# A change to a kernel

A Trainium2 kernel in Tile. Each change is traced through the code before it is run; then its result is given, and at the end why.

## The inputs

From the reference program:

~~~python
kernel_name = 'mk_decoder_postln_d1_seqx_r4_461b4e'
~~~

The reference program's inputs, by name, type and shape:

~~~text
x: float32 [8, 256, 256]
ctx_1024: float32 [8, 256, 256]
L0_attn_diff: float32 [4, 256, 256]
L0_attn_h_in_proj_w: float32 [1024, 256]
L0_attn_h_conv_w: float32 [512, 4]
L0_attn_h_conv_b: float32 [512]
L0_attn_h_x_proj_w: float32 [48, 512]
L0_attn_h_dt_proj_w: float32 [512, 16]
L0_attn_h_dt_proj_b: float32 [512]
L0_attn_h_A_log: float32 [512, 16]
L0_attn_h_D_param: float32 [512]
L0_attn_h_out_proj_w: float32 [256, 512]
L0_attn_d_in_proj_w: float32 [1024, 256]
L0_attn_d_conv_w: float32 [512, 4]
L0_attn_d_conv_b: float32 [512]
L0_attn_d_x_proj_w: float32 [48, 512]
L0_attn_d_dt_proj_w: float32 [512, 16]
L0_attn_d_dt_proj_b: float32 [512]
L0_attn_d_A_log: float32 [512, 16]
L0_attn_d_D_param: float32 [512]
L0_attn_d_out_proj_w: float32 [256, 512]
L0_xattn_Wq: float32 [256, 256]
L0_xattn_bq: float32 [256]
L0_xattn_Wk: float32 [256, 256]
L0_xattn_bk: float32 [256]
L0_xattn_Wv: float32 [256, 256]
L0_xattn_bv: float32 [256]
L0_xattn_Wo: float32 [256, 256]
L0_xattn_bo: float32 [256]
L0_xattn_W1: float32 [256, 1024]
L0_xattn_b1: float32 [1024]
L0_xattn_W2: float32 [1024, 256]
L0_xattn_b2: float32 [256]
L0_xattn_ln1_g: float32 [256]
L0_xattn_ln1_b: float32 [256]
L0_xattn_ln2_g: float32 [256]
L0_xattn_ln2_b: float32 [256]
L0_ffn_router_w: float32 [160, 256]
L0_ffn_expert_bias: float32 [160]
L0_ffn_w_gate: float32 [160, 128, 256]
L0_ffn_w_down: float32 [160, 256, 128]
L0_ffn_w_gate_shared: float32 [128, 256]
L0_ffn_w_down_shared: float32 [256, 128]
~~~

## The kernel

This version passes the check below.

~~~python
from contextlib import ExitStack
import concourse.bass as bass
import concourse.tile as tile
from concourse import mybir
from concourse.bass_types import dram_disjoint_views
from concourse.masks import make_identity
from concourse._compat import with_exitstack
F32 = mybir.dt.float32
AF = mybir.ActivationFunctionType
ALU = mybir.AluOpType
AX = mybir.AxisListType
P = 128
B, S, D = 8, 256, 256
KD = D // P
TT = S // P
DI = 512
KI = DI // P
NS = 16
RK = 16
NTAP = 4
FF = 1024
KF = FF // P
NE = 160
TOPK = 8
ROUTED_SCALE = 2.5
EPS = 1e-5
NG = 4
LEAD = 3
NT = 512
T = B * S
NTT = T // P
NBLK = T * TOPK // P + NE
QB = -(-NBLK // P)
LANES = 8
USUAL = T * TOPK // P + NE // 2 + LANES
PER = T // P
BIG = float(1 << 20)
C_CONVW = 0
C_CONVB = C_CONVW + KI * NTAP
C_DTB = C_CONVB + KI
C_D = C_DTB + KI
C_ALOG = C_D + KI
C_BQ = C_ALOG + KI * NS
C_BK = C_BQ + KD
C_B1 = C_BK + KD
C_G1 = C_B1 + KF
C_H1 = C_G1 + KD
C_END = C_H1 + KD
R_BV, R_BO, R_B2, R_G1, R_H1, R_G2, R_H2 = (i * D for i in range(7))
R_EB = 7 * D
R_END = R_EB + NE
@with_exitstack
def decoder_layer(
    ctx: ExitStack,
    tc: tile.TileContext,
    x: bass.AP,
    x_t: bass.AP,
    cx: bass.AP,
    cx_t: bass.AP,
    in_w: bass.AP,
    xp_w: bass.AP,
    dt_w: bass.AP,
    out_w: bass.AP,
    attn_w: bass.AP,
    w1: bass.AP,
    w2: bass.AP,
    router: bass.AP,
    cols: bass.AP,
    rows: bass.AP,
    experts: bass.AP,
    shared: bass.AP,
    out: bass.AP,
):
    nc = tc.nc
    PSUM = bass.MemoryType.PSUM
    keep = ctx.enter_context(tc.tile_pool(name="keep", bufs=1))
    pools = {}
    small = ctx.enter_context(tc.tile_pool(name="small", bufs=4))
    dram = ctx.enter_context(tc.tile_pool(name="dram", bufs=1, space=bass.MemoryType.DRAM))
    ident = keep.tile([P, P], F32, name="ident")
    make_identity(nc, ident)
    eps = keep.tile([P, 1], F32, name="eps")
    nc.vector.memset(eps, EPS)
    x3_t = keep.tile([P, KD, B * S], F32, name="x3_t")
    x3_d = dram.tile([T, D], F32, name="x3_d")
    y_d = dram.tile([NBLK * P, D], F32, name="y_d")
    tab_d = dram.tile([NE * T, 1], F32, name="tab_d")
    tab_views = dram_disjoint_views(tab_d, NTT * TOPK)
    wts_all = keep.tile([P, NTT, TOPK], F32, name="wts_all")
    which_all = keep.tile([P, NTT, TOPK], F32, name="which_all")
    place_all = keep.tile([P, NTT, TOPK], F32, name="place_all")
    first_place = keep.tile([P, NE], F32, name="first_place")
    nc.gpsimd.iota(first_place, pattern=[[T, NE]], base=0, channel_multiplier=0, allow_small_or_imprecise_dtypes=True)
    so_far = keep.tile([P, NE], F32, name="so_far")
    nc.gpsimd.iota(so_far, pattern=[[T // P, NE]], base=0, channel_multiplier=0, allow_small_or_imprecise_dtypes=True)
    tiny = keep.tile([P, 1], F32, name="tiny")
    nc.vector.memset(tiny, 1e-9)
    expert_no = keep.tile([P, NE], F32, name="expert_no")
    nc.gpsimd.iota(expert_no, pattern=[[1, NE]], base=0, channel_multiplier=0, allow_small_or_imprecise_dtypes=True)
    pair_no = keep.tile([P, NTT, TOPK], F32, name="pair_no")
    nc.gpsimd.iota(
        pair_no, pattern=[[P * TOPK, NTT], [1, TOPK]], base=0, channel_multiplier=TOPK,
        allow_small_or_imprecise_dtypes=True,
    )
    ones = keep.tile([P, P], F32, name="ones")
    nc.vector.memset(ones, 1.0)
    before_me = keep.tile([P, P], F32, name="before_me")
    nc.gpsimd.affine_select(
        out=before_me, in_=ones, pattern=[[1, P]], compare_op=ALU.is_gt, fill=0.0, base=0, channel_multiplier=-1
    )
    def bank(name):
        return pools["ps"].tile([P, NT], F32, tag="ps", name=name)
    def exps():
        return nc.scalar.preload_act_table_set("natural_log_exp_and_others")
    def scaling(src, name):
        st = small.tile([P, TT, 6], F32, tag="st", name=f"st_{name}")
        mv = small.tile([P, TT, 2], F32, tag="mv", name=f"mv_{name}")
        rs = small.tile([P, TT], F32, tag="rs", name=f"rs_{name}")
        nm = small.tile([P, TT], F32, tag="nm", name=f"nm_{name}")
        nb = small.tile([P, TT], F32, tag="nb", name=f"nb_{name}")
        for c in range(TT):
            nc.vector.bn_stats(st[:, c, :], src[:, c, :])
        for c in range(TT):
            nc.vector.bn_aggr(mv[:, c, :], st[:, c, :])
        nc.scalar.activation(rs, mv[:, :, 1], AF.Ln, bias=eps)
        nc.scalar.activation(rs, rs, AF.Exp, scale=-0.5)
        nc.scalar.activation(nm, mv[:, :, 0], AF.Identity, scale=-1.0)
        for c in range(TT):
            nc.scalar.activation(nb[:, c : c + 1], nm[:, c : c + 1], AF.Identity, scale=rs[:, c : c + 1])
        return rs, nb
    def layernorm(dst, src, name):
        rs, nb = scaling(src, name)
        for c in range(TT):
            nc.scalar.activation(
                dst[:, c, :], src[:, c, :], AF.Identity, bias=nb[:, c : c + 1], scale=rs[:, c : c + 1]
            )
    def turned(src, name):
        pt = bank(f"pt_{name}").rearrange("p (k t) -> p k t", k=KD)
        for k in range(KD):
            for c in range(TT):
                nc.tensor.transpose(pt[:, k, c * P : (c + 1) * P], src[:, c, k * P : (k + 1) * P], ident)
        return pt
    def mid(row, n):
        return row[:, None, :].to_broadcast([P, n, row.shape[-1]])
    with ExitStack() as first:
        wts = first.enter_context(tc.tile_pool(name="wts", bufs=1))
        m1 = first.enter_context(tc.tile_pool(name="m1", bufs=1))
        m2 = first.enter_context(tc.tile_pool(name="m2", bufs=2))
        m3 = first.enter_context(tc.tile_pool(name="m3", bufs=3))
        m4 = first.enter_context(tc.tile_pool(name="m4", bufs=4))
        pools["ps"] = first.enter_context(tc.tile_pool(name="ps_front", bufs=2, space=PSUM))
        acc = first.enter_context(tc.tile_pool(name="acc_front", bufs=2, space=PSUM))
        held = first.enter_context(tc.tile_pool(name="held", bufs=1, space=PSUM))
        a1 = first.enter_context(tc.tile_pool(name="a1", bufs=1))
        a2 = first.enter_context(tc.tile_pool(name="a2", bufs=2))
        dr = first.enter_context(tc.tile_pool(name="dr", bufs=2, space=bass.MemoryType.DRAM))
        def weight(src, k, n, name):
            t = wts.tile([P, k, n], F32, name=name)
            nc.sync.dma_start(t, src.rearrange("(k p) n -> p k n", p=P))
            return t
        def load_x(b):
            xt = m2.tile([P, KD, S], F32, tag="xt", name=f"xt_{b}")
            nc.sync.dma_start(xt, x_t[:, b, :].rearrange("(k p) t -> p k t", p=P))
            return xt
        cv = wts.tile([P, C_END], F32, name="cv")
        nc.sync.dma_start(cv, cols)
        xt0 = load_x(0)
        in_sb = weight(in_w, KD, 2 * DI, "in_sb")
        xp_sb = weight(xp_w, KI, RK + 2 * NS, "xp_sb")
        dt_sb = wts.tile([RK, DI], F32, name="dt_sb")
        nc.sync.dma_start(dt_sb, dt_w)
        out_sb = weight(out_w, KI, D, "out_sb")
        rv = wts.tile([P, R_END], F32, name="rv")
        nc.sync.dma_start(rv, rows.partition_broadcast(P))
        wq, wk, wv, wo = (weight(attn_w[i], KD, D, f"attn_w{i}") for i in range(4))
        w1_sb = weight(w1, KD, FF, "w1_sb")
        w2_sb = weight(w2, KF, D, "w2_sb")
        rt_sb = weight(router, KD, NE, "rt_sb")
        none = wts.tile([P, D], F32, name="none")
        nc.gpsimd.memset(none, BIG)
        def fill():
            w = none.shape[-1]
            v = tab_d.rearrange("(i p n) o -> p i (n o)", p=P, n=w // 2)
            nc.sync.dma_start(v, none[:, None, : w // 2].to_broadcast([P, NE * T * 2 // (P * w), w // 2]))
            nc.sync.dma_start(
                y_d[USUAL * P :, :].rearrange("(p a n) d -> p a (n d)", p=P, n=w // D),
                none[:, None, :].to_broadcast([P, (NBLK - USUAL) * D // w, w]),
            )
        na = wts.tile([P, KI * NS], F32, name="na")
        exps()
        nc.scalar.activation(na, cv[:, C_ALOG : C_ALOG + KI * NS], AF.Exp)
        nc.vector.tensor_scalar_mul(na, na, -1.0)
        hb = rv[:, R_H1 : R_H1 + D]
        diag = wts.tile([P, KI, P], F32, name="diag")
        for k in range(KI):
            nc.vector.tensor_scalar_mul(diag[:, k, :], ident, cv[:, C_D + k : C_D + k + 1])
        decay = [held.tile([P, 2, S], F32, name=f"decay{j}") for j in range(KI // 2)]
        for t in decay:
            nc.vector.memset(t[:, :, 0:1], 0.0)
        states = held.tile([P, KI, S], F32, name="states")
        states_f = states.rearrange("p k t -> p (k t)")
        def head(b, xt, made):
            u = m1.tile([P, KI, S], F32, tag="u", name=f"u_{b}")
            sz = m2.tile([P, KI, S], F32, tag="sz", name=f"sz_{b}")
            def projected(j):
                pj = bank(f"pj_{b}_{j}").rearrange("p (e t) -> p e t", e=2)
                for e in range(2):
                    o = (2 * j + e) * P
                    for k in range(KD):
                        nc.tensor.matmul(
                            pj[:, e, :], in_sb[:, k, o : o + P], xt[:, k, :], start=(k == 0), stop=(k == KD - 1)
                        )
                return pj
            for j in range(KI // 2):
                pj = projected(j)
                yield
                for e in range(2):
                    k = 2 * j + e
                    nc.scalar.activation(
                        u[:, k, :], pj[:, e, :], AF.Identity, bias=cv[:, C_CONVB + k : C_CONVB + k + 1],
                        scale=cv[:, C_CONVW + (k + 1) * NTAP - 1 : C_CONVW + (k + 1) * NTAP],
                    )
                yield
                for e in range(2):
                    k = 2 * j + e
                    for i in range(NTAP - 1):
                        late = NTAP - 1 - i
                        nc.vector.scalar_tensor_tensor(
                            u[:, k, late:], pj[:, e, : S - late],
                            cv[:, C_CONVW + k * NTAP + i : C_CONVW + k * NTAP + i + 1], u[:, k, late:], ALU.mult, ALU.add,
                        )
                    if e == 0:
                        yield
            for j in range(KI // 2):
                pz = projected(KI // 2 + j)
                yield
                nc.scalar.copy(sz[:, 2 * j : 2 * j + 2, :], pz)
            nc.scalar.activation(u, u, AF.Silu)
            nc.scalar.activation(sz, sz, AF.Silu)
            exps()
            px = bank(f"px_{b}")
            for k in range(KI):
                nc.tensor.matmul(px[: RK + 2 * NS, :S], xp_sb[:, k, :], u[:, k, :], start=(k == 0), stop=(k == KI - 1))
            yield
            xd = m2.tile([RK + 2 * NS, S], F32, tag="xd", name=f"xd_{b}")
            nc.scalar.copy(xd, px[: RK + 2 * NS, :S])
            bc_d = dr.tile([2, NS, S], F32, tag="bc_d", name=f"bc_d_{b}")
            nc.sync.dma_start(bc_d.rearrange("a n t -> (a n) t"), xd[RK:, :])
            made["bc_d"] = bc_d
            v = m1.tile([P, KI, S], F32, tag="v", name=f"v_{b}")
            e = m1.tile([P, KI, S], F32, tag="e", name=f"e_{b}")
            delta = m2.tile([P, KI, S], F32, tag="delta", name=f"delta_{b}")
            for j in range(KI // 2):
                pd = bank(f"pd_{b}_{j}").rearrange("p (e t) -> p e t", e=2)
                for i in range(2):
                    k = 2 * j + i
                    nc.tensor.matmul(pd[:, i, :], dt_sb[:, k * P : (k + 1) * P], xd[:RK, :], start=True, stop=True)
                yield
                for i in range(2):
                    k = 2 * j + i
                    nc.scalar.activation(
                        v[:, k, :], pd[:, i, :], AF.Identity, bias=cv[:, C_DTB + k : C_DTB + k + 1]
                    )
            nc.scalar.activation(e, v, AF.Abs)
            yield
            nc.scalar.activation(e, e, AF.Exp, scale=-1.0)
            nc.scalar.activation(delta, e, AF.Identity, bias=ones[:, 0:1])
            yield
            nc.vector.scalar_tensor_tensor(e, delta, 1.0, e, ALU.subtract, ALU.subtract)
            nc.scalar.preload_act_table_set("natural_log")
            nc.scalar.activation(delta, delta, AF.Ln)
            exps()
            nc.gpsimd.tensor_sub(delta, delta, e)
            yield
            yield
            nc.vector.scalar_tensor_tensor(delta, v, 0.0, delta, ALU.max, ALU.add)
            du = m2.tile([P, KI, S], F32, tag="du", name=f"du_{b}")
            nc.gpsimd.tensor_mul(du, delta, u)
            made.update(u=u, sz=sz, delta=delta, du=du)
        def bc_load(b, i, n, bc_d):
            t = m2.tile([P, NG, S], F32, tag=f"bc{i}", name=f"bc{i}_{b}_{n}")
            nc.sync.dma_start(t, bc_d[i, n : n + NG, :].partition_broadcast(P))
            return t
        def product(b, n, made):
            if n % NG == 0:
                made["b_rows"] = bc_load(b, 0, n, made["bc_d"])
            g = m4.tile([P, KI, S], F32, tag="g", name=f"g_{b}_{n}")
            nc.gpsimd.tensor_mul(g, made["du"], mid(made["b_rows"][:, n % NG, :], KI))
            made[n] = g.rearrange("p k t -> p (k t)")
        def decays(b, n, made):
            for k in range(KI):
                nc.scalar.activation(
                    decay[k // 2][:, k % 2, 1:], made["delta"][:, k, 1:], AF.Exp,
                    scale=na[:, k * NS + n : k * NS + n + 1],
                )
        def scans(b, n, made):
            gf = made.pop(n)
            for j in range(KI // 2):
                part = slice(j * NT, (j + 1) * NT)
                nc.vector.tensor_tensor_scan(
                    states_f[:, part], decay[j].rearrange("p k t -> p (k t)"), gf[:, part], 0.0, ALU.mult, ALU.add
                )
        def output(b, n, made):
            if n % NG == 0:
                made["c_rows"] = bc_load(b, 1, n, made["bc_d"])
            h = m3.tile([P, KI, S], F32, tag="h", name=f"h_{b}_{n}")
            hf = h.rearrange("p k t -> p (k t)")
            nc.vector.tensor_mul(h, states, mid(made["c_rows"][:, n % NG, :], KI))
            if n == 0:
                made["ya"] = [acc.tile([P, NT], F32, tag="acc", name=f"ya_{b}_{j}") for j in range(KI // 2)]
            ya, u = made["ya"], made["u"]
            for j in range(KI // 2):
                nc.tensor.matmul(ya[j], ident, hf[:, j * NT : (j + 1) * NT], start=(n == 0), stop=(n == NS - 1))
            if n == 0:
                for k in range(KI):
                    nc.tensor.matmul(
                        ya[k // 2][:, (k % 2) * S : (k % 2 + 1) * S], diag[:, k, :], u[:, k, :],
                        start=False, stop=False,
                    )
        def rest(b, sz, ya):
            xn = a2.tile([P, TT, D], F32, tag="xn", name=f"xn_{b}")
            nc.sync.dma_start(xn, x[b].rearrange("(c p) d -> p c d", p=P))
            ct = a2.tile([P, KD, S], F32, tag="ct", name=f"ct_{b}")
            nc.sync.dma_start(ct, cx_t[:, b, :].rearrange("(k p) t -> p k t", p=P))
            cn = a2.tile([P, TT, D], F32, tag="cn", name=f"cn_{b}")
            nc.sync.dma_start(cn, cx[b].rearrange("(c p) d -> p c d", p=P))
            for j in range(KI // 2):
                g = sz[:, 2 * j : 2 * j + 2, :].rearrange("p k t -> p (k t)")
                nc.vector.tensor_mul(g, g, ya[j])
            yield
            po = bank(f"po_{b}").rearrange("p (c d) -> p c d", c=TT)
            for c in range(TT):
                for k in range(KI):
                    nc.tensor.matmul(
                        po[:, c, :], sz[:, k, c * P : (c + 1) * P], out_sb[:, k, :],
                        start=(k == 0), stop=(k == KI - 1),
                    )
            yield
            def projected(w, src, name):
                pp = bank(f"p{name}_{b}").rearrange("p (m t) -> p m t", m=KD)
                for m in range(KD):
                    for k in range(KD):
                        nc.tensor.matmul(
                            pp[:, m, :], w[:, k, m * P : (m + 1) * P], src[:, k, :], start=(k == 0), stop=(k == KD - 1)
                        )
                return pp
            def biased(pp, bias, name):
                dst = a1.tile([P, KD, S], F32, tag=name, name=f"{name}_{b}")
                for m in range(KD):
                    nc.scalar.activation(dst[:, m, :], pp[:, m, :], AF.Identity, bias=cv[:, bias + m : bias + m + 1])
                return dst
            pk = projected(wk, ct, "kt")
            yield
            nc.vector.tensor_add(xn, xn, po)
            kt = biased(pk, C_BK, "kt")
            x1 = a2.tile([P, TT, D], F32, tag="x1", name=f"x1_{b}")
            layernorm(x1, xn, f"x1_{b}")
            yield
            val = a1.tile([P, TT, D], F32, tag="val", name=f"val_{b}")
            pv = bank(f"pv_{b}").rearrange("p (c d) -> p c d", c=TT)
            for c in range(TT):
                for k in range(KD):
                    nc.tensor.matmul(
                        pv[:, c, :], ct[:, k, c * P : (c + 1) * P], wv[:, k, :], start=(k == 0), stop=(k == KD - 1)
                    )
            yield
            nc.vector.tensor_add(val, pv, mid(rv[:, R_BV : R_BV + D], TT))
            pt = turned(x1, f"x1_{b}")
            yield
            x1t = a1.tile([P, KD, S], F32, tag="x1t", name=f"x1t_{b}")
            nc.scalar.copy(x1t, pt)
            pq = projected(wq, x1t, "qt")
            yield
            qt = biased(pq, C_BQ, "qt")
            x2 = a1.tile([P, TT, D], F32, tag="x2", name=f"x2_{b}")
            nc.vector.scalar_tensor_tensor(x2, cn, 2.0, x1, ALU.mult, ALU.add)
            nc.gpsimd.tensor_add(x2, x2, mid(rv[:, R_BO : R_BO + D], TT))
            nc.gpsimd.tensor_add(x1, x1, mid(rv[:, R_H2 : R_H2 + D], TT))
            psc = bank(f"psc_{b}").rearrange("p (c t) -> p c t", c=TT)
            for c in range(TT):
                for k in range(KD):
                    nc.tensor.matmul(
                        psc[:, c, :], qt[:, k, c * P : (c + 1) * P], kt[:, k, :], start=(k == 0), stop=(k == KD - 1)
                    )
            yield
            yield
            scale = 1.0 / 16.0
            top = small.tile([P, TT], F32, tag="top", name=f"top_{b}")
            nc.vector.tensor_reduce(top, psc, AX.X, ALU.max)
            nc.scalar.activation(top, top, AF.Identity, scale=-scale)
            total = small.tile([P, TT], F32, tag="total", name=f"total_{b}")
            prob = a1.tile([P, TT, S], F32, tag="prob", name=f"prob_{b}")
            for c in range(TT):
                nc.scalar.activation(
                    prob[:, c, :], psc[:, c, :], AF.Exp, bias=top[:, c : c + 1], scale=scale,
                    accum_out=total[:, c : c + 1],
                )
            yield
            nc.vector.reciprocal(total, total)
            pt = turned(prob, f"prob_{b}")
            yield
            prob_t = a1.tile([P, TT, S], F32, tag="prob_t", name=f"prob_t_{b}")
            nc.scalar.copy(prob_t, pt)
            pat = bank(f"pat_{b}").rearrange("p (m t) -> p m t", m=KD)
            for m in range(KD):
                for c in range(TT):
                    nc.tensor.matmul(
                        pat[:, m, :], val[:, c, m * P : (m + 1) * P], prob_t[:, c, :],
                        start=(c == 0), stop=(c == TT - 1),
                    )
            yield
            at = a1.tile([P, KD, S], F32, tag="x1t", name=f"at_{b}")
            nc.scalar.copy(at, pat)
            pm = bank(f"pm_{b}").rearrange("p (c d) -> p c d", c=TT)
            for c in range(TT):
                for k in range(KD):
                    nc.tensor.matmul(
                        pm[:, c, :], at[:, k, c * P : (c + 1) * P], wo[:, k, :], start=(k == 0), stop=(k == KD - 1)
                    )
            yield
            yield
            for c in range(TT):
                nc.vector.scalar_tensor_tensor(
                    x2[:, c, :], pm[:, c, :], total[:, c : c + 1], x2[:, c, :], ALU.mult, ALU.add
                )
            layernorm(x2, x2, f"x2_{b}")
            yield
            yield
            pt = turned(x2, f"x2_{b}")
            yield
            x2t = a1.tile([P, KD, S], F32, tag="x2t", name=f"x2t_{b}")
            for k in range(KD):
                nc.scalar.activation(
                    x2t[:, k, :], pt[:, k, :], AF.Identity, bias=cv[:, C_H1 + k : C_H1 + k + 1],
                    scale=cv[:, C_G1 + k : C_G1 + k + 1],
                )
            nc.gpsimd.tensor_mul(x2, x2, mid(rv[:, R_G1 : R_G1 + D], TT))
            nc.gpsimd.tensor_add(x2, x2, mid(hb, TT))
            ht = a1.tile([P, KF, S], F32, tag="ht", name=f"ht_{b}")
            for j in range(KF // 2):
                ph = bank(f"ph_{b}_{j}").rearrange("p (e t) -> p e t", e=2)
                for i in range(2):
                    f = 2 * j + i
                    for k in range(KD):
                        nc.tensor.matmul(
                            ph[:, i, :], w1_sb[:, k, f * P : (f + 1) * P], x2t[:, k, :],
                            start=(k == 0), stop=(k == KD - 1),
                        )
                yield
                for i in range(2):
                    f = 2 * j + i
                    nc.scalar.activation(ht[:, f, :], ph[:, i, :], AF.Relu, bias=cv[:, C_B1 + f : C_B1 + f + 1])
            pf = bank(f"pf_{b}").rearrange("p (c d) -> p c d", c=TT)
            for c in range(TT):
                for f in range(KF):
                    nc.tensor.matmul(
                        pf[:, c, :], ht[:, f, c * P : (c + 1) * P], w2_sb[:, f, :], start=(f == 0), stop=(f == KF - 1)
                    )
                yield
            yield
            nc.vector.tensor_add(x2, x2, pf)
            layernorm(x2, x2, f"ff_{b}")
            yield
            nc.gpsimd.tensor_mul(x2, x2, mid(rv[:, R_G2 : R_G2 + D], TT))
            nc.gpsimd.tensor_add(x2, x2, x1)
            yield
            yield
            x3 = a1.tile([P, TT, D], F32, tag="x2t", name=f"x3_{b}")
            layernorm(x3, x2, f"x3_{b}")
            nc.sync.dma_start(x3_d[b * S : (b + 1) * S, :].rearrange("(c p) d -> p c d", p=P), x3)
            yield
            yield
            pt = turned(x3, f"x3_{b}")
            yield
            xt = x3_t[:, :, b * S : (b + 1) * S]
            nc.scalar.copy(xt, pt)
            pl = bank(f"pl_{b}")[:, : TT * NE].rearrange("p (c e) -> p c e", c=TT)
            for c in range(TT):
                for k in range(KD):
                    nc.tensor.matmul(
                        pl[:, c, :], xt[:, k, c * P : (c + 1) * P], rt_sb[:, k, :], start=(k == 0), stop=(k == KD - 1)
                    )
            yield
            pr = a1.tile([P, TT, NE], F32, tag="pr", name=f"pr_{b}")
            nc.vector.tensor_add(pr, pl, mid(rv[:, R_EB : R_EB + NE], TT))
            nc.scalar.activation(pr, pr, AF.Sigmoid)
            exps()
            yield
            yield
            chosen = a1.tile([P, TT, NE], F32, tag="chosen", name=f"chosen_{b}")
            best = small.tile([P, TT, TOPK], F32, tag="best", name=f"best_{b}")
            which = small.tile([P, TT, TOPK], mybir.dt.uint32, tag="which", name=f"which_{b}")
            whichf = small.tile([P, TT, TOPK], F32, tag="whichf", name=f"whichf_{b}")
            den = small.tile([P, TT], F32, tag="den", name=f"den_{b}")
            for c in range(TT):
                nc.vector.max(best[:, c, :], pr[:, c, :])
                nc.vector.match_replace(chosen[:, c, :], best[:, c, :], pr[:, c, :], -1.0)
            nc.scalar.activation(chosen, chosen, AF.Relu, scale=-1.0)
            for c in range(TT):
                nc.vector.max_index(which[:, c, :], best[:, c, :], pr[:, c, :])
            nc.gpsimd.tensor_copy(whichf, which)
            nc.vector.tensor_reduce(den, best, AX.X, ALU.add)
            nc.scalar.activation(den, den, AF.Identity, bias=tiny)
            yield
            pn = bank(f"pn_{b}")
            for c in range(TT):
                at = pn[:, c * NE : (c + 1) * NE]
                nc.tensor.matmul(at, before_me, chosen[:, c, :], start=True, stop=False)
                nc.tensor.matmul(at, ones, so_far, start=False, stop=True)
                nc.gpsimd.tensor_add(so_far, so_far, chosen[:, c, :])
            nc.vector.reciprocal(den, den)
            yield
            yield
            place = place_all[:, b * TT : (b + 1) * TT, :]
            placei = small.tile([P, TT, TOPK], mybir.dt.int32, tag="placei", name=f"placei_{b}")
            expert = small.tile([P, TT, TOPK], mybir.dt.int32, tag="expert", name=f"expert_{b}")
            for c in range(TT):
                at = pn[:, c * NE : (c + 1) * NE]
                key = a1.tile([P, NE], F32, tag="key", name=f"key_{b}_{c}")
                nc.vector.scalar_tensor_tensor(key, at, 1.0, chosen[:, c, :], ALU.add, ALU.mult)
                nc.vector.max(place[:, c, :], key)
            nc.vector.tensor_scalar_add(place, place, -1.0)
            nc.vector.tensor_copy(placei, place)
            nc.vector.tensor_single_scalar(expert, placei, T.bit_length() - 1, op=ALU.logical_shift_right)
            ordered = which_all[:, b * TT : (b + 1) * TT, :]
            nc.vector.tensor_copy(ordered, expert)
            scattered.append(scatter(b, placei))
            yield
            for c in range(TT):
                i = b * TT + c
                match = a1.tile([P, TOPK, TOPK], F32, tag="match", name=f"match_{b}_{c}")
                nc.vector.tensor_tensor(
                    match, ordered[:, c, :, None].to_broadcast([P, TOPK, TOPK]),
                    whichf[:, c, None, :].to_broadcast([P, TOPK, TOPK]), ALU.is_equal,
                )
                nc.vector.tensor_mul(match, match, best[:, c, None, :].to_broadcast([P, TOPK, TOPK]))
                nc.vector.tensor_reduce(wts_all[:, i, :], match, AX.X, ALU.add)
                nc.vector.tensor_scalar(
                    wts_all[:, i, :], wts_all[:, i, :], den[:, c : c + 1], ROUTED_SCALE, ALU.mult, ALU.mult
                )
        def scatter(b, placei):
            for c in range(TT):
                for j in range(TOPK):
                    i = b * TT + c
                    nc.gpsimd.indirect_dma_start(
                        out=tab_views[i * TOPK + j], out_offset=bass.IndirectOffsetOnAxis(ap=placei[:, c, j : j + 1], axis=0),
                        in_=pair_no[:, i, j : j + 1], in_offset=None,
                    )
                    if j % 2:
                        yield
        def go(stages):
            while stages:
                try:
                    return next(stages[0])
                except StopIteration:
                    stages.pop(0)
        rows_made = [{} for _ in range(B)]
        heads, rests, scattered = [], [], []
        E_ = mybir.EngineType
        with tc.manual_schedule(engines={E_.PE, E_.Activation, E_.DVE, E_.Pool}):
            for _ in head(0, xt0, rows_made[0]):
                pass
            nc.gpsimd.tensor_add(hb, hb, rv[:, R_B2 : R_B2 + D])
            steps = [(b, n) for b in range(B) for n in range(NS)]
            ahead = 0
            for i, (b, n) in enumerate(steps):
                made = rows_made[b]
                if n == 0:
                    if b + 1 < B:
                        heads.append(head(b + 1, load_x(b + 1), rows_made[b + 1]))
                    if b == 0:
                        product(0, 0, made)
                        ahead = 1
                        decays(0, 0, made)
                        fill()
                if n == NS - 2:
                    while heads:
                        go(heads)
                scans(b, n, made)
                while ahead < min(i + LEAD + 1, len(steps)) and "du" in rows_made[steps[ahead][0]]:
                    product(*steps[ahead], rows_made[steps[ahead][0]])
                    ahead += 1
                if i + 1 < len(steps):
                    decays(*steps[i + 1], rows_made[steps[i + 1][0]])
                if n == 0 and b > 0:
                    before = rows_made[b - 1]
                    rests.append(rest(b - 1, before["sz"], before["ya"]))
                    next(rests[-1])
                else:
                    go(rests)
                if n % 2 == 0:
                    go(heads)
                output(b, n, made)
                go(rests)
                go(heads)
                go(scattered)
                if len(rests) > 1:
                    go(rests)
            rests.append(rest(B - 1, made["sz"], made["ya"]))
            while rests:
                go(rests)
            while scattered:
                go(scattered)
    I32 = mybir.dt.int32
    blk = ctx.enter_context(tc.tile_pool(name="blk", bufs=1))
    pools["ps"] = ctx.enter_context(tc.tile_pool(name="ps", bufs=4, space=PSUM))
    acc = ctx.enter_context(tc.tile_pool(name="acc", bufs=4, space=PSUM))
    b2 = ctx.enter_context(tc.tile_pool(name="b2", bufs=2))
    b3 = ctx.enter_context(tc.tile_pool(name="b3", bufs=3))
    b4 = ctx.enter_context(tc.tile_pool(name="b4", bufs=4))
    sh = blk.tile([P, KD * P + D], F32, name="sh")
    nc.sync.dma_start(sh, shared)
    nblk = blk.tile([P, NE], F32, name="nblk")
    nblki = blk.tile([P, NE], I32, name="nblki")
    upto = blk.tile([P, NE], F32, name="upto")
    total = bank("total")[:, :NE]
    nc.tensor.matmul(total, ones, so_far, start=True, stop=True)
    nc.vector.tensor_sub(nblk, total, first_place)
    nc.vector.tensor_scalar_add(nblk, nblk, float(P - 1))
    nc.vector.tensor_copy(nblki, nblk)
    nc.vector.tensor_single_scalar(nblki, nblki, 7, op=ALU.logical_shift_right)
    nc.vector.tensor_copy(nblk, nblki)
    nc.vector.tensor_tensor_scan(upto, ones[:, 0:1].to_broadcast([P, NE]), nblk, 0.0, ALU.mult, ALU.add)
    moved = blk.tile([P, NE], F32, name="moved")
    nc.vector.tensor_sub(moved, upto, nblk)
    nc.vector.scalar_tensor_tensor(moved, moved, float(P), first_place, ALU.mult, ALU.subtract)
    slot = blk.tile([P, NTT, TOPK], F32, name="slot")
    sloti = blk.tile([P, NTT, TOPK], I32, name="sloti")
    turn = blk.tile([P, QB], I32, name="turn")
    nc.gpsimd.iota(turn, pattern=[[P, QB]], base=0, channel_multiplier=1)
    lanei = blk.tile([P, QB], I32, name="lanei")
    nc.vector.tensor_single_scalar(lanei, turn, LANES - 1, op=ALU.bitwise_and)
    nc.vector.tensor_single_scalar(turn, turn, LANES.bit_length() - 1, op=ALU.logical_shift_right)
    step = blk.tile([P, QB], F32, name="step")
    nc.vector.tensor_copy(step, turn)
    block_no = blk.tile([P, QB], F32, name="block_no")
    nc.vector.tensor_copy(block_no, lanei)
    leni = blk.tile([P, 1], I32, name="leni")
    lane_len = blk.tile([P, 1], F32, name="lane_len")
    nc.vector.tensor_scalar_add(lane_len, upto[:, NE - 1 : NE], float(LANES - 1))
    nc.vector.tensor_copy(leni, lane_len)
    nc.vector.tensor_single_scalar(leni, leni, LANES.bit_length() - 1, op=ALU.logical_shift_right)
    nc.vector.tensor_copy(lane_len, leni)
    lane_ends = blk.tile([P, LANES], F32, name="lane_ends")
    for i in range(LANES):
        nc.vector.tensor_scalar_mul(lane_ends[:, i : i + 1], lane_len, float(i + 1))
    nc.vector.scalar_tensor_tensor(
        block_no, block_no, lane_len, step, ALU.mult, ALU.add
    )
    past = blk.tile([P, QB], F32, name="past")
    nc.vector.tensor_scalar(past, step, lane_len, float(2 * NBLK), ALU.is_ge, ALU.mult)
    nc.vector.tensor_add(block_no, block_no, past)
    of_expert = blk.tile([P, QB], F32, name="of_expert")
    row = blk.tile([P, QB], F32, name="row")
    rowi = blk.tile([P, QB], I32, name="rowi")
    for q in range(QB):
        junk = b2.tile([P, NE], F32, tag="junk", name=f"bjunk_{q}")
        nc.vector.scalar_tensor_tensor(
            junk, upto, block_no[:, q : q + 1], nblk, ALU.is_le, ALU.mult, accum_out=row[:, q : q + 1]
        )
        junk = b2.tile([P, NE], F32, tag="junk", name=f"ejunk_{q}")
        nc.vector.tensor_scalar(
            junk, upto, block_no[:, q : q + 1], None, ALU.is_le, ALU.add, accum_out=of_expert[:, q : q + 1]
        )
    nc.vector.tensor_sub(row, block_no, row)
    nc.vector.scalar_tensor_tensor(row, of_expert, float(PER), row, ALU.mult, ALU.add)
    nc.vector.tensor_copy(rowi, row)
    pairs = blk.tile([P, QB * P], I32, name="pairs")
    tokens = blk.tile([P, QB * P], I32, name="tokens")
    experts_at = blk.tile([P, QB * P], I32, name="experts_at")
    of_row = blk.tile([P, QB * P], F32, name="of_row")
    for q in range(QB):
        got = b2.tile([P, P], F32, tag="got", name=f"got_{q}")
        nc.vector.memset(got, BIG)
        nc.gpsimd.indirect_dma_start(
            out=got, out_offset=None, in_=tab_d.rearrange("(r n) o -> r (n o)", n=P),
            in_offset=bass.IndirectOffsetOnAxis(ap=rowi[:, q : q + 1], axis=0),
            bounds_check=NE * PER - 1, oob_is_err=False,
        )
        pq = bank(f"pq_{q}")
        nc.tensor.transpose(pq[:, :P], got, ident)
        nc.vector.tensor_copy(pairs[:, q * P : (q + 1) * P], pq[:, :P])
        de = b2.tile([P, P], F32, tag="de", name=f"de_{q}")
        nc.vector.tensor_scalar_mul(de, ident, of_expert[:, q : q + 1])
        pe = bank(f"pe_{q}")
        nc.tensor.matmul(pe[:, :P], ones, de, start=True, stop=True)
        nc.vector.tensor_copy(of_row[:, q * P : (q + 1) * P], pe[:, :P])
    nc.vector.tensor_single_scalar(tokens, pairs, 3, op=ALU.logical_shift_right)
    same = blk.tile([P, QB * P], F32, name="same")
    nc.vector.memset(same[:, :LANES], 0.0)
    nc.vector.tensor_tensor(same[:, LANES:], of_row[:, LANES:], of_row[:, : QB * P - LANES], ALU.is_equal)
    nc.vector.scalar_tensor_tensor(of_row, same, float(NE), of_row, ALU.mult, ALU.max)
    nc.vector.tensor_copy(experts_at, of_row)
    we = [blk.tile([P, KD * P + D], F32, name=f"we{i}") for i in range(LANES)]
    xg = [blk.tile([P, D], F32, name=f"xg{i}") for i in range(LANES)]
    for t in xg:
        nc.gpsimd.memset(t, 0.0)
    diags = blk.tile([P, NTT, TOPK, P], F32, name="diags")
    hs = blk.tile([P, T], F32, name="hs")
    def fetch(i):
        w = we[i % LANES]
        ev = nc.values_load(
            experts_at[0:1, i : i + 1], engines=[mybir.EngineType.SP], min_val=0, max_val=NE - 1,
            skip_runtime_bounds_check_because="the number past the last expert makes the DMA skip",
        )
        nc.sync.dma_start(
            w, experts[bass.ds(ev, 1), :, :].rearrange("o p n -> p (o n)"),
            bounds_check="skip_entire_dma",
        )
        nc.gpsimd.indirect_dma_start(
            out=xg[i % LANES], out_offset=None, in_=x3_d,
            in_offset=bass.IndirectOffsetOnAxis(ap=tokens[:, i : i + 1], axis=0),
            bounds_check=T - 1, oob_is_err=False,
        )
    def block(i):
        w = we[i % LANES]
        x = xg[i % LANES]
        pt = bank(f"bt_{i}")[:, : KD * P]
        for k in range(KD):
            nc.tensor.transpose(pt[:, k * P : (k + 1) * P], x[:, k * P : (k + 1) * P], ident)
        xt = b3.tile([P, KD * P], F32, tag="bx", name=f"bx_{i}")
        nc.vector.tensor_copy(xt, pt)
        ph = bank(f"bh_{i}")[:, :P]
        for k in range(KD):
            nc.tensor.matmul(
                ph, w[:, k * P : (k + 1) * P], xt[:, k * P : (k + 1) * P], start=(k == 0), stop=(k == KD - 1)
            )
        g = b3.tile([P, P], F32, tag="bg", name=f"bg_{i}")
        nc.scalar.activation(g, ph, AF.Silu)
        py = acc.tile([P, NT], F32, tag="acc", name=f"by_{i}")[:, :D]
        nc.tensor.matmul(py, g, w[:, KD * P :], start=True, stop=True)
        y = b4.tile([P, D], F32, tag="bo", name=f"bo_{i}")
        if i % 2:
            nc.scalar.copy(y, py)
        else:
            nc.vector.tensor_copy(y, py)
        nc.sync.dma_start(y_d[i * P : (i + 1) * P, :], y)
    def slots():
        lo = blk.tile([P, NTT * TOPK], I32, name="lo")
        bi = blk.tile([P, NTT * TOPK], I32, name="bi")
        bf = blk.tile([P, NTT * TOPK], F32, name="bf")
        lane = blk.tile([P, NTT * TOPK], F32, name="lane")
        flat = sloti.rearrange("p i j -> p (i j)")
        nc.vector.tensor_copy(flat, slot.rearrange("p i j -> p (i j)"))
        nc.vector.tensor_single_scalar(lo, flat, P - 1, op=ALU.bitwise_and)
        nc.vector.tensor_single_scalar(bi, flat, P.bit_length() - 1, op=ALU.logical_shift_right)
        nc.vector.tensor_copy(bf, bi)
        nc.vector.tensor_scalar(lane, bf, lane_ends[:, 0:1], None, ALU.is_ge)
        for i in range(1, LANES - 1):
            nc.vector.scalar_tensor_tensor(lane, bf, lane_ends[:, i : i + 1], lane, ALU.is_ge, ALU.add)
        jump = blk.tile([P, 1], F32, name="jump")
        nc.vector.tensor_scalar(jump, lane_len, float(-LANES), 1.0, ALU.mult, ALU.add)
        nc.vector.tensor_scalar_mul(lane, lane, jump)
        nc.vector.scalar_tensor_tensor(bf, bf, float(LANES), lane, ALU.mult, ALU.add)
        lof = lane
        nc.vector.tensor_copy(lof, lo)
        nc.vector.scalar_tensor_tensor(bf, bf, float(P), lof, ALU.mult, ALU.add)
        nc.vector.tensor_copy(flat, bf)
    def aside(i):
        for j in range(TOPK):
            nc.vector.tensor_scalar_mul(diags[:, i, j, :], ident, wts_all[:, i, j : j + 1])
            junk = b2.tile([P, NE], F32, tag="junk", name=f"sjunk_{i}_{j}")
            nc.vector.scalar_tensor_tensor(
                junk, expert_no, which_all[:, i, j : j + 1], moved, ALU.is_equal, ALU.mult,
                accum_out=slot[:, i, j : j + 1],
            )
        nc.vector.tensor_add(slot[:, i, :], slot[:, i, :], place_all[:, i, :])
        if i % 4 == 0:
            ph = bank(f"sh_{i}")
            t0 = i * P
            for k in range(KD):
                nc.tensor.matmul(
                    ph, sh[:, k * P : (k + 1) * P], x3_t[:, k, t0 : t0 + NT], start=(k == 0), stop=(k == KD - 1)
                )
            nc.scalar.activation(hs[:, t0 : t0 + NT], ph, AF.Silu)
    for i in range(LANES - 1):
        fetch(i)
    for i in range(USUAL):
        if i + LANES - 1 < USUAL:
            fetch(i + LANES - 1)
        block(i)
        if i % 8 == 4 and i // 8 < NTT:
            aside(i // 8)
        if i == 8 * NTT:
            slots()
    more = nc.values_load(leni[0:1, 0:1], min_val=1, max_val=NBLK // LANES)
    with tc.If(more > USUAL // LANES):
        for i in range(USUAL, USUAL + LANES - 1):
            fetch(i)
        for i in range(USUAL, NBLK):
            if i + LANES - 1 < NBLK:
                fetch(i + LANES - 1)
            block(i)
    tc.keep_in_program_order(exps())
    for b in range(B):
        xs = b2.tile([P, TT, D], F32, tag="xs", name=f"xs_{b}")
        nc.sync.dma_start(xs, x3_d[b * S : (b + 1) * S, :].rearrange("(c p) d -> p c d", p=P))
        on = b2.tile([P, TT, D], F32, tag="on", name=f"on_{b}")
        pn = acc.tile([P, NT], F32, tag="acc", name=f"yn_{b}").rearrange("p (c d) -> p c d", c=TT)
        for c in range(TT):
            i = b * TT + c
            y8 = b4.tile([P, TOPK, D], F32, tag="y8", name=f"y8_{i}")
            for j in range(TOPK):
                nc.gpsimd.indirect_dma_start(
                    out=y8[:, j, :], out_offset=None, in_=y_d,
                    in_offset=bass.IndirectOffsetOnAxis(ap=sloti[:, i, j : j + 1], axis=0),
                )
            nc.tensor.matmul(pn[:, c, :], hs[:, i * P : (i + 1) * P], sh[:, KD * P :], start=True, stop=False)
            for j in range(TOPK):
                nc.tensor.matmul(pn[:, c, :], diags[:, i, j, :], y8[:, j, :], start=False, stop=(j == TOPK - 1))
        nc.vector.tensor_add(xs, xs, pn)
        layernorm(on, xs, f"on_{b}")
        nc.sync.dma_start(out[b].rearrange("(c p) d -> p c d", p=P), on)
def laid_out(inputs):
    import numpy as np
    def get(name):
        return np.asarray(inputs[name])
    def columns(v, width=1):
        return v.reshape(-1, P, width).transpose(1, 0, 2).reshape(P, -1)
    a, m, f = "L0_attn_h_", "L0_xattn_", "L0_ffn_"
    gate = get(f + "w_gate").transpose(0, 2, 1).reshape(NE, KD, P, P).transpose(2, 0, 1, 3).reshape(P, NE, KD * P)
    down = get(f + "w_down").transpose(2, 0, 1)
    both = np.concatenate([gate, down], axis=2).transpose(1, 0, 2)
    gate_s = get(f + "w_gate_shared").T.reshape(KD, P, P).transpose(1, 0, 2).reshape(P, -1)
    arrays = {
        "x": get("x"),
        "x_t": get("x").transpose(2, 0, 1),
        "cx": get("ctx_1024"),
        "cx_t": get("ctx_1024").transpose(2, 0, 1),
        "in_w": get(a + "in_proj_w").T,
        "xp_w": get(a + "x_proj_w").T,
        "dt_w": get(a + "dt_proj_w").T,
        "out_w": get(a + "out_proj_w").T,
        "attn_w": np.stack([get(m + n) for n in ("Wq", "Wk", "Wv", "Wo")]),
        "w1": get(m + "W1"),
        "w2": get(m + "W2"),
        "router": get(f + "router_w").T,
        "cols": np.concatenate(
            [
                columns(get(a + "conv_w"), NTAP),
                columns(get(a + "conv_b")),
                columns(get(a + "dt_proj_b")),
                columns(get(a + "D_param")),
                columns(get(a + "A_log"), NS),
                columns(get(m + "bq")),
                columns(get(m + "bk")),
                columns(get(m + "b1")),
                columns(get(m + "ln1_g")),
                columns(get(m + "ln1_b")),
            ],
            axis=1,
        ),
        "rows": np.concatenate(
            [get(m + n) for n in ("bv", "bo", "b2", "ln1_g", "ln1_b", "ln2_g", "ln2_b")] + [get(f + "expert_bias")]
        ),
        "experts": both,
        "shared": np.concatenate([gate_s, get(f + "w_down_shared").T], axis=1),
    }
    return {n: np.ascontiguousarray(v) for n, v in arrays.items()}
def kernel(**inputs):
    import concourse.bacc as bacc
    from concourse.bass_utils import run_bass_kernel_spmd
    nc = bacc.Bacc("TRN2", target_bir_lowering=False, num_devices=1)
    arrays, args = {}, []
    for name, a in laid_out(inputs).items():
        arrays[f"in_{name}_dram"] = a
        args.append(
            nc.dram_tensor(f"in_{name}_dram", a.shape, mybir.dt.from_np(a.dtype), kind="ExternalInput").ap()
        )
    args.append(nc.dram_tensor("out_0_dram", (B, S, D), F32, kind="ExternalOutput").ap())
    with tile.TileContext(nc) as tc:
        decoder_layer(tc, *args)
    r = run_bass_kernel_spmd(nc, [arrays], core_ids=[0])
    return r.results[0]["out_0_dram"]
~~~

## The check

Each version is built for the chip and then run in the instruction-level simulator with its race detector on. The run must end, and the outputs must be finite and agree with the reference within bounds. A version can fail by a data race, a semaphore race, a deadlock, NaN or inf, wrong values, a read of memory that it has not written, or a refusal by the build. The simulator fills memory that was never written with NaN and refuses most reads of bytes that still belong to an earlier tile. Tile gives a tile its slot at its first write; tiles of one tag take their slots in the order in which the code first writes them, while other ready work may be reordered; a deadlock over slots is found when the kernel is built.

## Change 1, to the kernel above

~~~diff
--- before.py
+++ after.py
@@ -45,9 +45,10 @@
 C_B1 = C_BK + KD
 C_G1 = C_B1 + KF
 C_H1 = C_G1 + KD
-C_END = C_H1 + KD
-R_BV, R_BO, R_B2, R_G1, R_H1, R_G2, R_H2 = (i * D for i in range(7))
-R_EB = 7 * D
+C_BV = C_H1 + KD
+C_END = C_BV + KD
+R_BO, R_B2, R_G1, R_H1, R_G2, R_H2 = (i * D for i in range(6))
+R_EB = 6 * D
 R_END = R_EB + NE
 @with_exitstack
 def decoder_layer(
@@ -178,11 +179,13 @@
         rt_sb = weight(router, KD, NE, "rt_sb")
         none = wts.tile([P, D], F32, name="none")
         nc.gpsimd.memset(none, BIG)
-        def fill():
+        def fill_table():
+            w = none.shape[-1] // 2
+            v = tab_d.rearrange("(i p n) o -> p i (n o)", p=P, n=w)
+            nc.scalar.dma_start(v, none[:, None, :w].to_broadcast([P, NE * T // (P * w), w]))
+        def fill_rows():
             w = none.shape[-1]
-            v = tab_d.rearrange("(i p n) o -> p i (n o)", p=P, n=w // 2)
-            nc.sync.dma_start(v, none[:, None, : w // 2].to_broadcast([P, NE * T * 2 // (P * w), w // 2]))
-            nc.sync.dma_start(
+            nc.scalar.dma_start(
                 y_d[USUAL * P :, :].rearrange("(p a n) d -> p a (n d)", p=P, n=w // D),
                 none[:, None, :].to_broadcast([P, (NBLK - USUAL) * D // w, w]),
             )
@@ -200,7 +203,7 @@
         states = held.tile([P, KI, S], F32, name="states")
         states_f = states.rearrange("p k t -> p (k t)")
         def head(b, xt, made):
-            u = m1.tile([P, KI, S], F32, tag="u", name=f"u_{b}")
+            u = m2.tile([P, KI, S], F32, tag="u", name=f"u_{b}")
             sz = m2.tile([P, KI, S], F32, tag="sz", name=f"sz_{b}")
             def projected(j):
                 pj = bank(f"pj_{b}_{j}").rearrange("p (e t) -> p e t", e=2)
@@ -265,6 +268,7 @@
             yield
             nc.scalar.activation(e, e, AF.Exp, scale=-1.0)
             nc.scalar.activation(delta, e, AF.Identity, bias=ones[:, 0:1])
+            yield
             yield
             nc.vector.scalar_tensor_tensor(e, delta, 1.0, e, ALU.subtract, ALU.subtract)
             nc.scalar.preload_act_table_set("natural_log")
@@ -300,12 +304,13 @@
                 nc.vector.tensor_tensor_scan(
                     states_f[:, part], decay[j].rearrange("p k t -> p (k t)"), gf[:, part], 0.0, ALU.mult, ALU.add
                 )
-        def output(b, n, made):
+        def read_out(b, n, made):
             if n % NG == 0:
                 made["c_rows"] = bc_load(b, 1, n, made["bc_d"])
             h = m3.tile([P, KI, S], F32, tag="h", name=f"h_{b}_{n}")
-            hf = h.rearrange("p k t -> p (k t)")
             nc.vector.tensor_mul(h, states, mid(made["c_rows"][:, n % NG, :], KI))
+            made["h"] = h.rearrange("p k t -> p (k t)")
+        def summed(b, n, made, hf):
             if n == 0:
                 made["ya"] = [acc.tile([P, NT], F32, tag="acc", name=f"ya_{b}_{j}") for j in range(KI // 2)]
             ya, u = made["ya"], made["u"]
@@ -364,7 +369,7 @@
                         pv[:, c, :], ct[:, k, c * P : (c + 1) * P], wv[:, k, :], start=(k == 0), stop=(k == KD - 1)
                     )
             yield
-            nc.vector.tensor_add(val, pv, mid(rv[:, R_BV : R_BV + D], TT))
+            nc.scalar.copy(val, pv)
             pt = turned(x1, f"x1_{b}")
             yield
             x1t = a1.tile([P, KD, S], F32, tag="x1t", name=f"x1t_{b}")
@@ -478,12 +483,12 @@
             for c in range(TT):
                 for k in range(KD):
                     nc.tensor.matmul(
-                        pl[:, c, :], xt[:, k, c * P : (c + 1) * P], rt_sb[:, k, :], start=(k == 0), stop=(k == KD - 1)
-                    )
+                        pl[:, c, :], xt[:, k, c * P : (c + 1) * P], rt_sb[:, k, :], start=(k == 0), stop=False
+                    )
+                nc.tensor.matmul(pl[:, c, :], ones[0:1, :], rv[0:1, R_EB : R_EB + NE], start=False, stop=True)
             yield
             pr = a1.tile([P, TT, NE], F32, tag="pr", name=f"pr_{b}")
-            nc.vector.tensor_add(pr, pl, mid(rv[:, R_EB : R_EB + NE], TT))
-            nc.scalar.activation(pr, pr, AF.Sigmoid)
+            nc.scalar.activation(pr, pl, AF.Sigmoid)
             exps()
             yield
             yield
@@ -560,6 +565,13 @@
         with tc.manual_schedule(engines={E_.PE, E_.Activation, E_.DVE, E_.Pool}):
             for _ in head(0, xt0, rows_made[0]):
                 pass
+            def with_values():
+                pb = bank("pb")
+                for k in range(KD):
+                    bv = a1.tile([P, P], F32, tag="key", name=f"bv_{k}")
+                    nc.vector.tensor_scalar_mul(bv, ones, cv[:, C_BV + k : C_BV + k + 1])
+                    nc.tensor.matmul(pb[:, :D], bv, wo[:, k, :], start=(k == 0), stop=(k == KD - 1))
+                nc.vector.tensor_add(rv[:, R_BO : R_BO + D], rv[:, R_BO : R_BO + D], pb[:, :D])
             nc.gpsimd.tensor_add(hb, hb, rv[:, R_B2 : R_B2 + D])
             steps = [(b, n) for b in range(B) for n in range(NS)]
             ahead = 0
@@ -572,7 +584,6 @@
                         product(0, 0, made)
                         ahead = 1
                         decays(0, 0, made)
-                        fill()
                 if n == NS - 2:
                     while heads:
                         go(heads)
@@ -582,20 +593,30 @@
                     ahead += 1
                 if i + 1 < len(steps):
                     decays(*steps[i + 1], rows_made[steps[i + 1][0]])
+                go(rests)
+                if i > 0:
+                    b0, n0 = steps[i - 1]
+                    summed(b0, n0, rows_made[b0], rows_made[b0]["h"])
+                if n % 2 == 0:
+                    go(heads)
+                read_out(b, n, made)
                 if n == 0 and b > 0:
                     before = rows_made[b - 1]
                     rests.append(rest(b - 1, before["sz"], before["ya"]))
                     next(rests[-1])
                 else:
                     go(rests)
-                if n % 2 == 0:
-                    go(heads)
-                output(b, n, made)
-                go(rests)
                 go(heads)
                 go(scattered)
                 if len(rests) > 1:
                     go(rests)
+                if (b, n) == (0, 0):
+                    with_values()
+                if (b, n) == (0, 4):
+                    fill_table()
+                if (b, n) == (1, 4):
+                    fill_rows()
+            summed(B - 1, NS - 1, made, made["h"])
             rests.append(rest(B - 1, made["sz"], made["ya"]))
             while rests:
                 go(rests)
@@ -847,11 +868,12 @@
                 columns(get(m + "b1")),
                 columns(get(m + "ln1_g")),
                 columns(get(m + "ln1_b")),
+                columns(get(m + "bv")),
             ],
             axis=1,
         ),
         "rows": np.concatenate(
-            [get(m + n) for n in ("bv", "bo", "b2", "ln1_g", "ln1_b", "ln2_g", "ln2_b")] + [get(f + "expert_bias")]
+            [get(m + n) for n in ("bo", "b2", "ln1_g", "ln1_b", "ln2_g", "ln2_b")] + [get(f + "expert_bias")]
         ),
         "experts": both,
         "shared": np.concatenate([gate_s, get(f + "w_down_shared").T], axis=1),
~~~

### Trace

1. Hunks in order.
   - Constants: `C_BV` is appended and `C_END` becomes 110. The `R_*` offsets lose bv, so `rv` shrinks by 1024 B.
   - `fill` splits into `fill_table` and `fill_rows`, issued from `nc.scalar`.
   - `u` moves from `m1` to `m2`: one more 4096 B slot.
   - `head` gains one `yield` after `delta`.
   - `output` splits into `read_out` (DVE, tag `h`) and `summed` (PE, tag `acc`).
   - `val` is now a plain ScalarE copy of `pv`.
   - The router bias enters `pl` by a one-row matmul, and the sigmoid reads `pl`.
   - `with_values` (bank `pb`, tag `key`) is new.
   - The step loop is reordered.
   - `laid_out` moves bv from rows to columns.

2. Layout. `columns(get(m + "bv"))` is last in `cols` and `C_BV = C_H1 + KD` is last in the constants, which agrees. The row array is bo, b2, g1, h1, g2, h2, expert bias, matching `R_BO`..`R_EB`. These close.

3. Does attention keep its value bias? `with_values` fills `bv` with the bias on each contraction row, so `pb[m, n] = sum_k bv[k] wo[k, n]`, and it is added to `R_BO`. Probabilities times `1/total` sum to one, so bv·wo is the right constant. `x2` first reads `R_BO` in rest(0), which starts at (1,0), after (0,0). `bv` needs 512 B in tag `key`, whose maximum is 640 B. Closed.

4. Router bias. `ones[0:1, :]` and `rv[0:1, R_EB : R_EB + NE]` are fp32 SBUF operands on partition 0 with K=1, and the output is `[128,160]`. The c=0 group is complete before c=1 starts, so a cleared bit in the shared bank harms nothing (the Trainium skill's PSUM page: only bits are cleared, not data). Closed.

5. Fills. `fill_table`: w=128, and 160·2048/(128·128)=20 broadcasts of `[P,128]`, the same bytes as before. It is traced at (0,4), and the first scatter comes in rest(0), after (1,0). `fill_rows`: (288−216)·256/256=72, traced at (1,4), before any block writes `y_d`. Closed.

6. Space. Bytes per partition, tiles rounded to 32:
   - keep 21952; small 4·608=2432
   - wts 448+8192+768+2048+4096+6784+8192+8192+8192+1280+1024+256+2048=51520
   - m1 8192; m2 2·27648=55296; m3 12288; m4 16384
   - a1 28032; a2 16384

   The total is 212480 B, against about 212,800 B. It fits by about 300 B. The skill's SBUF page gives the limit only as about 208 KiB, so the margin is thin but positive.

7. Split output. `summed(b, n)` runs one step after `read_out(b, n)`. `h` has three slots: at (b,3) `read_out` wants the slot of h(b,0), whose matmuls were traced at (b,1). `ya_b` is first written at (b,1), after rest(b−1) piece 1 read `ya_{b-1}` at (b,0). `u_b` is read at (b,1) after head(b+1) wrote `u_{b+1}` at (b,0), which two slots permit. Closed.

8. Banks: `ps_front` has `bufs=2`, and `tc.manual_schedule` covers PE, Activation, DVE and Pool, so each runs in the written order. Within a head at most one bank is live. Within a rest, `po` and `pk` are both live between pieces 3 and 4. At (1,1) `pj0`, `po` are held and `pk` waits. The release of `po` is `nc.vector.tensor_add(xn, xn, po)`, and the DVE work ahead of it (a head's scalar_tensor_tensor on `pj0`, the scans) needs nothing on PE after `pk`. That closes.

9. Slots of `sz`: tag in `m2`, two slots. sz_{b+1} is first written by `nc.scalar.copy(sz[:, 2 * j : 2 * j + 2, :], pz)` in head(b+1), and needs sz_{b-1} released. Its last reader is the `po` matmul of rest(b−1), piece 2. Does piece 2 always precede that copy? Head pieces: yields 1–6 cover the two `pj` rounds, piece 7 writes pz0, piece 8 copies pz0 and writes pz1. Even steps run two pieces and odd steps one, so n=0: 1,2; n=1: 3; n=2: 4,5; n=3: 6; n=4: 7 (early), 8 (late). The copy is at (b,4) late.

10. The pieces of `rest` have 37 yields: 1–7 through `pq`, 8–9 `psc`, 10 prob, 11, 12, 13–14 `pm`, 15–16, 17, 18–21 `ph`, 22–24 `pf`, 25, 26–27, 28–29 x3, 30, 31 `pl`, 32–33, 34, 35–36 `pn`, 37. Call 38 ends it, and `go` then runs piece 2 of the next rest in the same call. Calls per step are early and mid, plus an extra while `len(rests) > 1`. At n=0 the mid call is the new rest's piece 1.
    - b=1: one at n=0, two each for n=1..15, so rest(0) reaches 31.
    - b=2: n=0: 32, 33; n=1: 34–36; n=2: 37, then 38 with rest(1) piece 2 at mid. By n=15 rest(1) is at 28.
    - b=3: n=0: 29, 30; n=1: 31–33; n=2: 34–36; n=3: 37, then 38/piece 2 at mid. By n=15: 26.
    - b=4: n=0: 27, 28; n=1..3: 29–37; n=4: 38/piece 2 early, piece 3 mid. By n=15: 25.
    - b=5: n=0: 26, 27; n=1..3: 28–36; n=4: 37 early, 38/piece 2 mid. By n=15: 24.
    - b=6: n=0: 25, 26; n=1..3: 27–35; n=4: 36 early, 37 mid, 38/piece 2 only in the extra call.

11. So at (6,4) the written order is: piece 36; `summed(6,3)`; head(7) piece 7 (PE writes pz0); `read_out`; rest(4) piece 37 (DVE reads `pn`); late `go(heads)`, head(7) piece 8 (ACT copies pz0 into sz_7, PE writes pz1); `go(scattered)`; extra call: rest(4) ends, rest(5) piece 2 (PE writes `po`, reading sz_5). Head(7) exists since b+1=7 < 8.

12. Does this only wait, or cycle? The copy into sz_7 needs a slot; they hold sz_6 (unread by rest(6) yet) and sz_5, whose last reader is the `po` matmul. pz1 takes the bank freed by `pn`. `po` then needs a bank: pz0 is freed only by the blocked copy, and pz1 only by the next copy into the same sz_7, behind it on ACT. PE waits for ACT and ACT waits for PE. No other slot exists in either tag, so the cycle closes on every schedule.

13. Did the earlier order avoid it? There n=0 of b=1 gave the rest two calls (piece 1 and a `go` after `output`), so rest(0) stood at 32, not 31, after b=1. Carried through, (6,4) has 37 early and 38/piece 2 in the second `go(rests)`, before the late `go(heads)`. Its extra-call case falls at b=7, where no head follows. The one lost call moves it to b=6.

14. Ranking. The slot cycle over `sz` and `ps` at (6,4) is certain and is found when the kernel is built. The thin space margin is the only other risk at build. Values, fills and data ordering check out. The forecast is a deadlock over slots.

Verdict before the run: it deadlocks (chance of passing: 5 in 100).

### Result

The version deadlocked.

~~~text
DeadlockException: Deadlock detected!
Tile xn_7_4713 (needed by I-4714, InstDMACopy from kernel.py::327) is waiting for a slot of tag 'xn' of pool 'a2' (bufs=2); all of that tag's slots are held by xn_5_3517, xn_6_4121.
Tile ct_7_4715 (needed by I-4716, InstDMACopy from kernel.py::329) is waiting for a slot of tag 'ct' of pool 'a2' (bufs=2); all of that tag's slots are held by ct_5_3519, ct_6_4123.
Tile cn_7_4717 (needed by I-4718, InstDMACopy from kernel.py::331) is waiting for a slot of tag 'cn' of pool 'a2' (bufs=2); all of that tag's slots are held by cn_5_3521, cn_6_4125.
Tile bc1_6_12_3997 (needed by I-3998, InstDMACopy from kernel.py::286) is waiting for a slot of tag 'bc1' of pool 'm2' (bufs=2); all of that tag's slots are held by bc1_6_4_3664, bc1_6_8_3863.
Tile sz_7_3507 (needed by I-3680, InstTensorCopy from kernel.py::240) is waiting for a slot of tag 'sz' of pool 'm2' (bufs=2); all of that tag's slots are held by sz_5_2283, sz_6_2896.
Tile po_5_3702 (needed by I-3703, InstMatmult from kernel.py::339) is waiting for a slot of tag 'ps' of pool 'ps_front' (bufs=2); all of that tag's slots are held by pj_7_2_3659, pj_7_3_3681.
Tile g_6_10_3813 (needed by I-3814, InstTensorTensor from kernel.py::292) is waiting for a slot of tag 'g' of pool 'm4' (bufs=4); all of that tag's slots are held by g_6_6_3610, g_6_7_3648, g_6_8_3715, g_6_9_3768.
If the tiles on a line above must be live at the same time, raise bufs= for their tag or give some of them another tag.
  line 893, in kernel: with tile.TileContext(nc) as tc:
~~~

## Trying a fix

Steps 11 and 12 found it: `sz_7` waits for `sz_5`, while `po_5` waits for the two `ps` banks of `pj_7_2` and `pj_7_3`. A repair has to write rest(5) piece 2 before head(7) piece 8; moving the extra `go(rests)` does that without more space.

~~~diff
--- before.py
+++ after.py
@@ -607,8 +607,8 @@
                 else:
                     go(rests)
+                if len(rests) > 1:
+                    go(rests)
                 go(heads)
                 go(scattered)
-                if len(rests) > 1:
-                    go(rests)
                 if (b, n) == (0, 0):
                     with_values()
~~~

The number of calls per step stays as counted. At (6,4) `po_5` takes the bank of `pn`, releases `sz_5`, and the copy of pz0 follows. For b=1 to 5 piece 2 already precedes it, and b=7 has no head. At (6,5) `pk` waits only for the add on `po`, which needs nothing later on PE. The remaining risk is a hidden fault in the moved bias sums. Chance of passing: 85 in 100.

The patched version passed the check.

The patch cures the fault: the run confirms that moving the extra `go(rests)` ahead of the late `go(heads)` removes the cycle and that no second fault stops the build; the patched version was not run on a chip. It gives up the late head piece's place ahead of the extra rest piece while two rests are open. The words "A repair has to" are too strict: a third slot for `sz` would also open the cycle, but its 4096 B do not fit in the thin margin that step 6 leaves. Restoring the lost rest call at (1,0) is another place to mend, which no run tried. No run tested the bias sums alone.

## Why change 1 failed

The deciding rule is the check's: tiles of one tag take slots in written order, and a slot cycle is found at build.

In the starting kernel `output` was followed by `go(rests)` even at n=0. In change 1 the early `go(rests)` takes its place, but at (1,0) it finds no rest open, so rest(0) ends b=1 at piece 31 and not 32. Carried forward, that one call kept rest(5) piece 2 ahead of head(7)'s late `go(heads)` in the starting kernel. The other waiting tiles of the message are likely consequences.

On a chip. The build stops while the instructions are being ordered, so no program exists and nothing reaches a chip.

The trace in hindsight. The forecast before the first run was right, and steps 9 to 12 decided it.

Step 8 is false in "Within a head at most one bank is live": `pj_7_2` and `pj_7_3` are both held by head(7).

Step 13 is incomplete in "Its extra-call case falls at b=7": the starting order also ends a rest in the extra call at (4,3), with calls 36, 37, then 38 with piece 2. That is harmless, because head(5) is then only at piece 6.

The patched version's pass settles step 6's thin margin, since it allocates the same tiles.

To carry over. When generators are interleaved by a fixed number of calls per step, recount the calls through every block after moving or dropping one. Where a slot's last reader is now written after the next tile's first write, check that the reader needs nothing that waits for that write, such as a bank that only that write frees.
